# A change to a kernel

A Trainium2 kernel in raw Bass. Each change is traced through the code before it is run; then its result is given, and at the end why.

## The kernel

This version passes the check below. Parts that the changes do not touch are left out, as marked.

~~~python
from contextlib import ExitStack
import concourse.bass as bass
from concourse import mybir
F32 = mybir.dt.float32
F32R = mybir.dt.float32r
BF16 = mybir.dt.bfloat16
U32 = mybir.dt.uint32
ALU = mybir.AluOpType
ACT = mybir.ActivationFunctionType
AX_X = mybir.AxisListType.X
P = 128
EPS = 1e-5
def from_zero(value):
    return max(value, 0) if isinstance(value, int) else value
def held(engine, register, value):
    if isinstance(value, int):
        return value
    engine.reg_mov(register, value)
    return register
def gnn_moe_program(nc, x, adj, gw1, gb1, gg1, gbe1, gw2, gb2, gg2, gbe2, wg, bg, fw1, fb1, fw2, fb2, out):
    B, N, D = x.shape
    H = gw1.shape[0]
    E, _, FH = fw1.shape
    KT = N // P
    HT = H // P
    FT = FH // P
    BG = 2
    G = B // BG
    T = BG * N
    J = T // P
    PAIRS = G // 2
    LOADS = 8
# ... lines 33 to 35 left out
    with ExitStack() as ctx:
        def sb(name, shape, dt):
            return ctx.enter_context(nc.sbuf_tensor(name, shape, dt))
        def sem(name):
            return ctx.enter_context(nc.semaphore(name))
# ... lines 41 to 44 left out
        ident = sb("ident", [P, P], F32)
# ... lines 46 to 50 left out
        adj_sb = sb("adj_sb", [P, KT, N], F32)
# ... lines 52 to 58 left out
        NV = 3 * HT + 3 + E * FT + E
        vec_rows = sb("vec_rows", [P, P], F32)
        vec = sb("vec", [P, P], F32)
# ... lines 62 to 67 left out
        def column(name, k=0):
            return vec[:, names[name] + k:names[name] + k + 1]
        gw1_raw = sb("gw1_raw", [P, HT, D], F32)
        gw2_raw = sb("gw2_raw", [P, H], F32)
        gw_t = sb("gw_t", [P, 2 * HT, P], F32)
# ... lines 73 to 82 left out
        def w1(part, e, f):
            return part[:, e * FH + f * P:e * FH + (f + 1) * P]
        def w2(part, e, f):
            at = W1C + (e * FT + f) * D
            return part[:, at:at + D]
        phase_buf = sb("phase_buf", [P, 4 * T], F32)
        xln = phase_buf[:, 0:2 * T].rearrange("p (u j d) -> p u j d", u=2, j=J)
# ... lines 90 to 92 left out
        x_mv = sb("x_mv", [P, 2, J, 2], F32)
        x_var = sb("x_var", [P, 2, J], F32)
        x_rstd = sb("x_rstd", [P, 2, J], F32)
# ... lines 96 to 101 left out
        bn_scale = sb("bn_scale", [P, HT + 1], F32)
        bn_shift = sb("bn_shift", [P, HT + 1], F32)
        bn_mean_scaled = sb("bn_mean_scaled", [P, HT + 1], F32)
        at = 0
        def carve(count):
            nonlocal at
            at += count
            assert at <= G * T
            return spare[:, at - count:at]
        y_norm = carve(T)
        x_norm = carve(T).rearrange("p (j d) -> p j d", j=J)
# ... lines 113 to 126 left out
        mask_dram = nc.dram_tensor("mask_dram", (2, E * J, P), BF16).ap()
        psum = ctx.enter_context(nc.psum_tensor("psum", [P, 8, T], F32))
        agg_ps = psum[:, 0:2, :]
        h1_ps = psum[:, 2:6, :].rearrange("p (u k) t -> p u k t", u=2)
# ... lines 131 to 134 left out
        work_b = psum[:, 7, :]
# ... lines 136 to 138 left out
        vec_loaded = sem("vec_loaded")
        gw_loaded = sem("gw_loaded")
        fw_loaded = sem("fw_loaded")
        x_load = [sem(f"x_load{i}") for i in range(LOADS)]
        x_loaded = sem("x_loaded")
# ... lines 144 to 147 left out
        adj_scaled = sem("adj_scaled")
        adj_turned = sem("adj_turned")
        a_t_ready = sem("a_t_ready")
        weights_turned = sem("weights_turned")
        weights_ready = sem("weights_ready")
        wg_split = sem("wg_split")
        fw_split = sem("fw_split")
        ln_stats_step = sem("ln_stats_step")
        ln_mv_ready = sem("ln_mv_ready")
        ln_var_step = sem("ln_var_step")
        ln_rstd_ready = sem("ln_rstd_ready")
        xln_ready = sem("xln_ready")
        agg_done = sem("agg_done")
# ... lines 161 to 168 left out
        bn_ready = sem("bn_ready")
# ... lines 170 to 173 left out
        y_normed = sem("y_normed")
        y_turned = sem("y_turned")
        x2_ready = sem("x2_ready")
        x_normed = sem("x_normed")
        xt_done = sem("xt_done")
        xt_hi_ready = sem("xt_hi_ready")
        xt_lo_ready = sem("xt_lo_ready")
        gate_done = sem("gate_done")
        gate_step = sem("gate_step")
        mask_ready = sem("mask_ready")
        mask_turned = sem("mask_turned")
        mask_t_ready = sem("mask_t_ready")
# ... lines 186 to 195 left out
        out_ready = sem("out_ready")
        out_stored = [sem(f"out_stored{u}") for u in range(2)]
        block = ctx.enter_context(nc.Block())
        def group_tiles(g):
            return x_sb[:, bass.ds(g * J, J), :]
        def group_columns(buf, g):
            return buf[:, bass.ds(g * T, T)]
        @block.sync
        def _(sp):
            wait_count = ctx.enter_context(sp.register("wait_count"))
            sp.dma_start(adj_sb[:], adj.rearrange("(p k) m -> p k m", k=KT)).then_inc(adj_loaded, 16)
            per = B // LOADS
            def load_x(i):
                sp.dma_start(x_sb[:, i * per * KT:(i + 1) * per * KT, :].rearrange("p (b k) d -> p b (k d)", k=KT),
                             x_rows[:, i * per:(i + 1) * per, :]).then_inc(x_load[i], 16)
            load_x(0)
            sp.wait_ge(vec_zeroed, 1)
            for name, source in (("gb1", gb1), ("gg1", gg1), ("gbe1", gbe1), ("gb2", gb2), ("gg2", gg2), ("gbe2", gbe2)):
                rows = source.shape[0] // P
                sp.dma_start(vec_rows[names[name]:names[name] + rows, :],
                             source.rearrange("(k p) -> k p", p=P)).then_inc(vec_loaded, 16)
            sp.dma_start(vec_rows[names["fb1"]:names["fb1"] + E * FT, :],
                         fb1.rearrange("e (f p) -> (e f) p", p=P)).then_inc(vec_loaded, 16)
            sp.dma_start(vec_rows[names["fb2"]:names["fb2"] + E, :], fb2).then_inc(vec_loaded, 16)
            sp.dma_start(gw1_raw[:], gw1.rearrange("(k p) d -> p k d", p=P)).then_inc(gw_loaded, 16)
            sp.dma_start(gw2_raw[:], gw2).then_inc(gw_loaded, 16)
            for i in range(1, LOADS):
                load_x(i)
            sp.dma_start(wg_raw[:], wg).then_inc(fw_loaded, 16)
            sp.dma_start(bg_sb[:], bg.unsqueeze(0).to_broadcast([P, E])).then_inc(fw_loaded, 16)
            sp.dma_start(fw_raw[:, 0:W1C].rearrange("p (e h) -> p e h", e=E),
                         fw1.rearrange("e d h -> d e h")).then_inc(fw_loaded, 16)
            sp.dma_start(fw_raw[:, W1C:W1C + W2C].rearrange("p (e f d) -> p e f d", e=E, f=FT),
                         fw2.rearrange("e (f p) d -> p e f d", p=P)).then_inc(fw_loaded, 16)
            for i in range(LOADS):
                sp.wait_ge(x_load[i], 16)
                sp.sem_inc(x_loaded, G // LOADS)
            def spread_mask(g, i, u):
                sp.wait_ge(mask_t_ready, g + 1)
                sp.dma_start(mask_dram[u], mask_t[:]).then_inc(mask_stored, 16)
                settled = held(sp, wait_count, g * 16 + 16)
                sp.wait_ge(vec_zeroed, 1)
                sp.wait_ge(mask_stored, settled)
                sp.wait_ge(masked, from_zero((g - 1) * E))
                sp.dma_start(mask_bc[:, u].rearrange("p e t -> p (e t)"),
                             mask_dram[u].rearrange("r q -> (r q)").unsqueeze(0).to_broadcast([P, E * T])
                             ).then_inc(mask_loaded[u], 16)
            def store_out(g, u):
                settled = held(sp, wait_count, g + 1)
                sp.wait_ge(vec_zeroed, 1)
                sp.wait_ge(out_ready, settled)
                sp.dma_start(out_rows[:, bass.ds(g * BG, BG), :],
                             out_sb[:, u].rearrange("p (b k) d -> p b (k d)", k=KT)).then_inc(out_stored[u], 16)
            sp.wait_ge(fw_split, 4)
            spread_mask(0, 0, 0)
            def turn(i, first=False, last=False):
                for u in range(2):
                    g = i * 2 + u
                    if not (first and u == 0):
                        store_out(g - 1, 1 - u)
                    if not (last and u == 1):
                        spread_mask(g + 1, i, 1 - u)
# ... lines 258 to 265 left out
        def _(pool):
            wait_count = ctx.enter_context(pool.register("wait_count"))
            steps = 0
            def const(ins):
                nonlocal steps
                steps += 1
                ins.then_inc(const_ready, 1)
# ... lines 273 to 287 left out
            pool.wait_ge(const_ready, steps)
            pool.wait_ge(deg_ready, 1)
            pool.tensor_tensor(dinv[:], deg[:], minus_half[:, 0:KT], ALU.pow).then_inc(dinv_ready, 1)
            def layer_norm_rstd(n, u):
                settled = held(pool, wait_count, n + 1)
                pool.wait_ge(vec_zeroed, 1)
                pool.wait_ge(ln_mv_ready, settled)
                pool.tensor_scalar(x_var[:, u], x_mv[:, u, :, 1], EPS, None, ALU.add).then_inc(ln_var_step, 1)
                pool.wait_ge(ln_var_step, n + 1)
                pool.tensor_tensor(x_rstd[:, u], x_var[:, u], minus_half[:], ALU.pow).then_inc(ln_rstd_ready, 1)
            def batch_norm_rstd(at, mean_var, count, done):
                pool.wait_ge(bn_mv_ready, done)
                pool.tensor_scalar(bn_var[:, at:at + count], mean_var, EPS, None, ALU.add).then_inc(bn_var_step, 1)
                pool.wait_ge(bn_var_step, done)
                pool.tensor_tensor(bn_rstd[:, at:at + count], bn_var[:, at:at + count], minus_half[:, 0:count],
                                   ALU.pow).then_inc(bn_rstd_ready, 1)
            with pool.Fori(0, PAIRS) as i:
                for u in range(2):
                    layer_norm_rstd(i * 2 + u, u)
            batch_norm_rstd(0, h_mv[:, :, 1], HT, 1)
            pool.wait_ge(fw_loaded, 64)
            for a, b in ((0, W1C), (W1C, W1C + W2C)):
                pool.tensor_copy(fw_hi[:, a:b], fw_raw[:, a:b]).then_inc(fw_split, 1)
            pool.wait_ge(fw_split, 2)
            for a, b in ((0, W1C), (W1C, W1C + W2C)):
                pool.tensor_tensor(fw_lo[:, a:b], fw_raw[:, a:b], fw_hi[:, a:b].bitcast(F32),
                                   ALU.subtract).then_inc(fw_split, 1)
            batch_norm_rstd(HT, y_mv[:, 1:2], 1, 2)
            layer_norm_rstd(G, 0)
            def turn(i, last=False):
                for u in range(2):
                    g = i * 2 + u
                    for e in range(E):
                        if e == 2 and not (last and u == 1):
                            layer_norm_rstd(g + 1 + G, 1 - u)
                        if e >= 1:
                            pool.wait_ge(masked, g * E + e + 1)
                            pool.wait_ge(added, from_zero(g * (E - 1) + e - 1))
                            pool.tensor_tensor(ffn_sum[:, u], ffn_sum[:, u], y_masked[:, e % 2],
                                               ALU.add).then_inc(added, 1)
            turn(0)
            with pool.Fori(1, PAIRS - 1) as i:
# ... lines 330 to 332 left out
        def _(act):
            def evacuate_hidden(g, u):
                act.wait_ge(h1_done, g + 1)
                for k in range(HT):
                    act.activation(group_columns(h1[:, k, :], g), h1_ps[:, u, k, :], ACT.Identity,
                                   bias=column("gb1", k)).then_inc(h1_ready, 1)
            def evacuate_aggregate(g, u):
                act.wait_ge(agg_done, g + 1)
                act.copy(agg_t[:, u], agg_ps[:, u]).then_inc(agg_copied, 1)
            act.wait_ge(weights_ready, 2)
            evacuate_aggregate(0, 0)
            evacuate_aggregate(1, 1)
            evacuate_hidden(0, 0)
# ... lines 346 to 349 left out
            evacuate_hidden(G - 1, 1)
            act.wait_ge(bn_ready, 1)
            def relu(i):
                for u in range(2):
                    g = i * 2 + u
                    act.wait_ge(y_done, from_zero(g - 1))
                    for k in range(HT):
                        act.activation(h_relu[:, u, k, :], group_columns(h1[:, k, :], g), ACT.Relu,
                                       bias=bn_shift[:, k:k + 1], scale=bn_scale[:, k:k + 1]).then_inc(relu_done, 1)
            relu(0)
            with act.Fori(1, PAIRS) as i:
                relu(i)
            def split_hi_x(n, u):
                act.wait_ge(xt_done, n + 1)
                act.copy(xt_hi[:, u], work_b).then_inc(xt_hi_ready, 1)
            split_hi_x(0, 0)
            def turn(i, last=False):
                for u in range(2):
                    g = i * 2 + u
                    for e in range(E):
                        q = g * E + e
                        r = e % 2
                        for f in range(FT):
                            act.wait_ge(up_done, q * FT + f + 1)
                            if f == 0:
                                act.wait_ge(lo_done, from_zero(q - 1))
                            act.activation(hid[:, r, f, :], hid_ps[:, r, f, :], ACT.Gelu,
                                           bias=column("fb1", e * FT + f)).then_inc(gelu_done, 1)
                        act.wait_ge(gelu_done, (q + 1) * FT)
                        act.wait_ge(down_done, from_zero(q - 1))
                        act.copy(hid_hi[:, r], hid[:, r]).then_inc(hi_done, 1)
                        if e == 4 and not (last and u == 1):
                            split_hi_x(g + 1, 1 - u)
            turn(0)
            with act.Fori(1, PAIRS - 1) as i:
# ... lines 385 to 387 left out
        def _(dve):
            wait_count = ctx.enter_context(dve.register("wait_count"))
            dve.wait_ge(const_ready, 5)
            dve.wait_ge(adj_loaded, 16)
            dve.tensor_tensor(adj_sb[:], adj_sb[:], eye[:], ALU.add).then_inc(adj_step, 1)
            dve.wait_ge(adj_step, 1)
            dve.tensor_reduce(row_sum[:], adj_sb[:], AX_X, ALU.add).then_inc(adj_step, 1)
            dve.tensor_tensor(eye_adj[:], adj_sb[:], eye[:], ALU.mult).then_inc(adj_step, 1)
            dve.wait_ge(adj_step, 3)
            dve.tensor_reduce(diag[:], eye_adj[:], AX_X, ALU.add).then_inc(adj_step, 1)
            dve.wait_ge(col_sum_done, 1)
            dve.tensor_tensor(deg[:], work_a[:, 0:KT], row_sum[:], ALU.add).then_inc(adj_step, 1)
            dve.wait_ge(adj_step, 5)
            dve.tensor_tensor(deg[:], deg[:], diag[:], ALU.subtract).then_inc(deg_ready, 1)
            dve.wait_ge(weights_turned, 1)
            dve.tensor_copy(vec[:], h1_ps[:, 0, 0, 0:P]).then_inc(weights_ready, 1)
            dve.wait_ge(weights_turned, 2)
            dve.tensor_copy(gw_t[:], h1_ps[:, 0, 1, :].rearrange("p (c q) -> p c q", q=P)).then_inc(weights_ready, 1)
            def layer_norm_stats(g, n, u):
                tiles = group_tiles(g)
                for j in range(J):
                    ins = dve.bn_stats(x_stats[:, u, j, :], tiles[:, j, :])
                ins.then_inc(ln_stats_step, 1)
                settled = held(dve, wait_count, n + 1)
                dve.wait_ge(vec_zeroed, 1)
                dve.wait_ge(ln_stats_step, settled)
                for j in range(J):
                    ins = dve.bn_aggr(x_mv[:, u, j, :], x_stats[:, u, j, :])
                ins.then_inc(ln_mv_ready, 1)
            def layer_norm_apply(target, g, n, u, ready):
                dve.wait_ge(ln_rstd_ready, n + 1)
                tiles = group_tiles(g)
                for j in range(J):
                    ins = dve.tensor_scalar(target[:, j, :], tiles[:, j, :], x_mv[:, u, j, 0:1],
                                            x_rstd[:, u, j:j + 1], ALU.subtract, ALU.mult)
                ins.then_inc(ready, 1)
            def hidden_stats(g):
                settled = held(dve, wait_count, g * HT + HT)
                dve.wait_ge(vec_zeroed, 1)
                dve.wait_ge(h1_ready, settled)
                for k in range(HT):
                    ins = dve.bn_stats(h_stats[:, k, bass.ds(g, 1), :].rearrange("p a s -> p (a s)"),
                                       group_columns(h1[:, k, :], g))
                ins.then_inc(h1_counted, 1)
            dve.wait_ge(x_loaded, 1)
            layer_norm_stats(0, 0, 0)
            dve.wait_ge(dinv_ready, 1)
            for k in range(KT):
                dve.tensor_scalar(adj_sb[:, k, :], adj_sb[:, k, :], dinv[:, k:k + 1], None,
                                  ALU.mult).then_inc(adj_scaled, 1)
            dve.wait_ge(adj_turned, 1)
            for k in range(KT):
                dve.tensor_scalar(a_t[:, k, :], work_b[:, k * N:(k + 1) * N], dinv[:, k:k + 1], None,
                                  ALU.mult).then_inc(a_t_ready, 1)
            def gnn_turn(i, first=False, last=False):
                for u in range(2):
                    g = i * 2 + u
                    if not (last and u == 1):
                        settled = held(dve, wait_count, g + 2)
                        dve.wait_ge(vec_zeroed, 1)
                        dve.wait_ge(x_loaded, settled)
                        layer_norm_stats(g + 1, g + 1, 1 - u)
                    dve.wait_ge(agg_done, from_zero(g - 1))
                    layer_norm_apply(xln[:, u], g, g, u, xln_ready)
                    if not (first and u == 0):
                        hidden_stats(g - 1)
            gnn_turn(0, first=True)
            with dve.Fori(1, PAIRS - 1) as i:
                gnn_turn(i)
            gnn_turn(PAIRS - 1, last=True)
            hidden_stats(G - 1)
            def batch_norm(at, count, mean, gamma, beta, done):
                dve.wait_ge(bn_rstd_ready, done)
                c = slice(at, at + count)
                dve.tensor_tensor(bn_scale[:, c], bn_rstd[:, c], gamma, ALU.mult).then_inc(bn_step, 1)
                dve.wait_ge(bn_step, from_zero(2 * done - 1))
                dve.tensor_tensor(bn_mean_scaled[:, c], mean, bn_scale[:, c], ALU.mult).then_inc(bn_step, 1)
                dve.wait_ge(bn_step, 2 * done)
                dve.tensor_tensor(bn_shift[:, c], beta, bn_mean_scaled[:, c], ALU.subtract).then_inc(bn_ready, 1)
            dve.wait_ge(h1_counted, G)
            for k in range(HT):
# ... lines 469 to 476 left out
            with dve.Fori(0, PAIRS) as i:
                for u in range(2):
                    g = i * 2 + u
                    dve.wait_ge(y_done, g + 1)
                    dve.tensor_scalar(group_columns(y, g), y_ps[:, u], column("gb2"), None,
                                      ALU.add).then_inc(y_ready, 1)
                    settled = held(dve, wait_count, g + 1)
                    dve.wait_ge(vec_zeroed, 1)
                    dve.wait_ge(y_ready, settled)
                    dve.bn_stats(y_stats[:, bass.ds(g, 1), :].rearrange("p a s -> p (a s)"),
                                 group_columns(y, g)).then_inc(y_counted, 1)
            dve.wait_ge(y_counted, G)
            dve.bn_aggr(y_mv[:], y_stats[:].rearrange("p g s -> p (g s)")).then_inc(bn_mv_ready, 1)
            batch_norm(HT, 1, y_mv[:, 0:1], column("gg2"), column("gbe2"), 2)
            dve.wait_ge(bn_ready, 2)
            def norm_y(n):
                dve.wait_ge(y_turned, from_zero(n))
                dve.tensor_scalar(y_norm, group_columns(y, n), bn_scale[:, HT:HT + 1], bn_shift[:, HT:HT + 1],
                                  ALU.mult, ALU.add).then_inc(y_normed, 1)
            def add_residual(n, u):
                dve.wait_ge(y_turned, n + 1)
                tiles = group_tiles(n)
                dve.tensor_tensor(tiles, work_a.rearrange("p (j d) -> p j d", j=J), tiles, ALU.add).then_inc(x2_ready, 1)
                settled = held(dve, wait_count, n + 1)
                dve.wait_ge(vec_zeroed, 1)
                dve.wait_ge(x2_ready, settled)
                layer_norm_stats(n, n + G, u)
            def norm_x(n, u):
                dve.wait_ge(xt_done, from_zero(n))
                layer_norm_apply(x_norm, n, n + G, u, x_normed)
            def split_lo_x(n, u):
                dve.wait_ge(xt_hi_ready, n + 1)
                dve.tensor_tensor(xt_lo[:, u], work_b, xt_hi[:, u].bitcast(F32), ALU.subtract).then_inc(xt_lo_ready, 1)
            def pick_experts(n):
                dve.wait_ge(gate_done, n + 1)
                bias = bg_sb[:].unsqueeze(1).to_broadcast([P, J, E])
                dve.tensor_tensor(gate[:], work_a[:, 0:J * E].rearrange("p (j e) -> p j e", j=J), bias,
                                  ALU.add).then_inc(gate_step, 1)
                settled = held(dve, wait_count, n * 4 + 1)
                dve.wait_ge(vec_zeroed, 1)
                dve.wait_ge(gate_step, settled)
                for j in range(J):
                    ins = dve.max(gate_max[:, j, :], gate[:, j, :])
                ins.then_inc(gate_step, 1)
                settled = held(dve, wait_count, n * 4 + 2)
                dve.wait_ge(vec_zeroed, 1)
                dve.wait_ge(gate_step, settled)
                for j in range(J):
                    ins = dve.max_index(gate_idx[:, j, :], gate_max[:, j, :], gate[:, j, :])
                ins.then_inc(gate_step, 1)
                dve.wait_ge(gate_step, n * 4 + 3)
                for k in range(2):
                    ins = dve.tensor_tensor(picked[:, k], expert_number[:],
                                            gate_idx[:, :, k:k + 1].to_broadcast([P, J, E]), ALU.is_equal)
                ins.then_inc(gate_step, 1)
                dve.wait_ge(gate_step, n * 4 + 4)
                dve.wait_ge(mask_turned, from_zero(n))
                dve.tensor_tensor(mask[:].rearrange("p e j -> p j e"), picked[:, 0], picked[:, 1],
                                  ALU.add).then_inc(mask_ready, 1)
            def copy_mask(n):
                dve.wait_ge(mask_turned, n + 1)
                dve.wait_ge(mask_stored, from_zero(n * 16))
                dve.tensor_copy(mask_t[:], work_b[0:E * J, 0:P]).then_inc(mask_t_ready, 1)
            def mask_expert(g, e, i, u):
                q = g * E + e
                dve.wait_ge(down_done, q + 1)
                if e == 0:
                    dve.wait_ge(mask_loaded[u], i * 16 + 16)
                    dve.wait_ge(sum_turned, from_zero(g - 1))
                    target = ffn_sum[:, u]
                else:
                    dve.wait_ge(added, from_zero(g * (E - 1) + (e - 2 if e > 2 else 0)))
                    target = y_masked[:, e % 2]
                dve.scalar_tensor_tensor(out=target, in0=ffn_ps[:, e % 2], scalar=column("fb2", e),
                                         in1=mask_bc[:, u, e, :], op0=ALU.add, op1=ALU.mult).then_inc(masked, 1)
            def split_lo_hidden(g, e):
                q = g * E + e
                dve.wait_ge(hi_done, q + 1)
                dve.wait_ge(down_done, from_zero(q - 1))
                dve.tensor_tensor(hid_lo[:, e % 2], hid[:, e % 2], hid_hi[:, e % 2].bitcast(F32),
                                  ALU.subtract).then_inc(lo_done, 1)
            def finish(o, i, u):
                dve.wait_ge(sum_turned, o + 1)
                dve.wait_ge(out_stored[u], from_zero(i * 16))
                dve.tensor_tensor(out_sb[:, u], work_b.rearrange("p (j d) -> p j d", j=J), group_tiles(o),
                                  ALU.add).then_inc(out_ready, 1)
            norm_y(0)
            add_residual(0, 0)
            norm_x(0, 0)
            split_lo_x(0, 0)
            pick_experts(0)
            copy_mask(0)
            def turn(i, first=False, last=False):
                for u in range(2):
                    g = i * 2 + u
                    prepare = not (last and u == 1)
                    for e in range(E):
                        q = g * E + e
                        if e >= 2:
                            mask_expert(g, e - 2, i, u)
                        elif not (first and u == 0):
                            mask_expert(g - 1, E - 2 + e, i, 1 - u)
                        if prepare:
                            if e == 0:
                                norm_y(g + 1)
                            if e == 1:
                                add_residual(g + 1, 1 - u)
                            if e == 3:
                                norm_x(g + 1, 1 - u)
                            if e == 4:
                                split_lo_x(g + 1, 1 - u)
                            if e == 6:
                                pick_experts(g + 1)
                            if e == 7:
                                copy_mask(g + 1)
                        if e == 5 and not (first and u == 0):
                            finish(g - 1, i if u else i - 1, 1 - u)
                        split_lo_hidden(g, e)
            turn(0, first=True)
            with dve.Fori(1, PAIRS - 1) as i:
                turn(i)
# ... lines 598 to 602 left out
        def _(pe):
            def turn_tiles(target, source, count):
                for j in range(count):
                    ins = pe.transpose(target[:, j * P:(j + 1) * P], source(j), ident[:])
                return ins
# ... lines 608 to 611 left out
                    ins = pe.matmul(work_a[:, k:k + 1], adj_sb[:, l, k::KT], ones[:, 0:1],
                                    start=(l == 0), stop=(l == KT - 1))
            ins.then_inc(col_sum_done, 1)
            pe.wait_ge(vec_loaded, 8 * 16)
            pe.transpose(h1_ps[:, 0, 0, 0:P], vec_rows[:], ident[:]).then_inc(weights_turned, 1)
            pe.wait_ge(gw_loaded, 32)
            ins = turn_tiles(h1_ps[:, 0, 1, :],
                             lambda c: gw1_raw[:, c, :] if c < HT else gw2_raw[:, (c - HT) * P:(c - HT + 1) * P], 2 * HT)
            ins.then_inc(weights_turned, 1)
            pe.wait_ge(adj_scaled, KT)
            ins = turn_tiles(work_b, lambda c: adj_sb[:, c % KT, (c // KT)::KT], KT * KT)
            ins.then_inc(adj_turned, 1)
            pe.wait_ge(a_t_ready, KT)
            pe.wait_ge(weights_ready, 2)
            def aggregate(g, u):
                pe.wait_ge(xln_ready, g + 1)
                pe.wait_ge(agg_copied, from_zero(g - 1))
                for b in range(BG):
                    for k in range(KT):
                        ins = pe.matmul(agg_ps[:, u, b * N:(b + 1) * N], xln[:, u, b * KT + k, :], a_t[:, k, :],
                                        start=(k == 0), stop=(k == KT - 1))
                ins.then_inc(agg_done, 1)
            def hidden(g, u):
                pe.wait_ge(agg_copied, g + 1)
                pe.wait_ge(h1_ready, from_zero((g - 1) * HT))
                for k in range(HT):
                    ins = pe.matmul(h1_ps[:, u, k, :], gw_t[:, k, :], agg_t[:, u], start=True, stop=True)
                ins.then_inc(h1_done, 1)
# ... lines 640 to 651 left out
            def second_layer(i):
                for u in range(2):
                    g = i * 2 + u
                    pe.wait_ge(relu_done, g * HT + HT)
                    pe.wait_ge(y_ready, from_zero(g - 1))
                    for k in range(HT):
                        ins = pe.matmul(y_ps[:, u], gw_t[:, HT + k, :], h_relu[:, u, k, :],
                                        start=(k == 0), stop=(k == HT - 1))
                    ins.then_inc(y_done, 1)
            second_layer(0)
            with pe.Fori(1, PAIRS) as i:
                second_layer(i)
            def turn_y(n):
                pe.wait_ge(y_normed, n + 1)
                pe.wait_ge(gate_step, from_zero((n - 1) * 4 + 1))
                turn_tiles(work_a, lambda j: y_norm[:, j * P:(j + 1) * P], J).then_inc(y_turned, 1)
            def turn_x(n):
                pe.wait_ge(x_normed, n + 1)
                pe.wait_ge(mask_t_ready, from_zero(n))
                turn_tiles(work_b, lambda j: x_norm[:, j, :], J).then_inc(xt_done, 1)
            def gate_scores(n, u):
                pe.wait_ge(xt_lo_ready, n + 1)
                pe.wait_ge(x2_ready, n + 1)
                for j in range(J):
                    c = slice(j * P, (j + 1) * P)
                    o = work_a[:, j * E:(j + 1) * E]
                    pe.matmul(o, xt_hi[:, u, c], wg_hi[:], start=True, stop=False)
                    pe.matmul(o, xt_hi[:, u, c], wg_lo[:], start=False, stop=False)
                    ins = pe.matmul(o, xt_lo[:, u, c], wg_hi[:], start=False, stop=True)
                ins.then_inc(gate_done, 1)
            def turn_mask(n):
                pe.wait_ge(mask_ready, n + 1)
                pe.wait_ge(out_ready, from_zero(n - 1))
                pe.matmul(work_b[0:E * J, 0:P], mask[:].rearrange("p e j -> p (e j)"), ident_bf[:],
                          start=True, stop=True).then_inc(mask_turned, 1)
            def turn_sum(o, u, last=False):
                pe.wait_ge(added, (o + 1) * (E - 1))
                pe.wait_ge(xt_lo_ready, G if last else o + 2)
                turn_tiles(work_b, lambda j: ffn_sum[:, u, j * P:(j + 1) * P], J).then_inc(sum_turned, 1)
            def up(g, e, u):
                q = g * E + e
                if e == 0:
                    pe.wait_ge(xt_lo_ready, g + 1)
                pe.wait_ge(gelu_done, from_zero((q - 1) * FT))
                for f in range(FT):
                    o = hid_ps[:, e % 2, f, :]
                    pe.matmul(o, w1(fw_hi, e, f), xt_hi[:, u], start=True, stop=False)
                    pe.matmul(o, w1(fw_hi, e, f), xt_lo[:, u], start=False, stop=False)
                    pe.matmul(o, w1(fw_lo, e, f), xt_hi[:, u], start=False, stop=True).then_inc(up_done, 1)
            def down(g, e):
                q = g * E + e
                pe.wait_ge(lo_done, q + 1)
                pe.wait_ge(masked, from_zero(q - 1))
                o = ffn_ps[:, e % 2]
                for f in range(FT):
                    pe.matmul(o, w2(fw_hi, e, f), hid_hi[:, e % 2, f, :], start=(f == 0), stop=False)
                    pe.matmul(o, w2(fw_hi, e, f), hid_lo[:, e % 2, f, :], start=False, stop=False)
                    ins = pe.matmul(o, w2(fw_lo, e, f), hid_hi[:, e % 2, f, :], start=False, stop=(f == FT - 1))
                ins.then_inc(down_done, 1)
            turn_y(0)
            turn_x(0)
            pe.wait_ge(wg_split, 2)
            gate_scores(0, 0)
            turn_mask(0)
            pe.wait_ge(fw_split, 4)
            def turn(i, first=False, last=False):
                for u in range(2):
                    g = i * 2 + u
                    prepare = not (last and u == 1)
                    for e in range(E):
                        up(g, e, u)
                        if prepare:
                            if e == 1:
                                turn_y(g + 1)
                            if e == 4:
                                turn_x(g + 1)
                            if e == 5:
                                gate_scores(g + 1, 1 - u)
                        if e == 5 and not (first and u == 0):
                            turn_sum(g - 1, 1 - u)
                        if e == 7 and prepare:
                            turn_mask(g + 1)
                        if e >= 2:
                            down(g, e - 2)
                        elif not (first and u == 0):
                            down(g - 1, E - 2 + e)
# ... lines 738 to 740 left out
            turn(PAIRS - 1, last=True)
            for e in (E - 2, E - 1):
                down(G - 1, e)
            turn_sum(G - 1, 1, last=True)
_INS = ["x", "adj", "L0_gnn_W1", "L0_gnn_b1", "L0_gnn_g1", "L0_gnn_be1", "L0_gnn_W2", "L0_gnn_b2", "L0_gnn_g2",
        "L0_gnn_be2", "L0_ffn_Wg", "L0_ffn_bg", "L0_ffn_W1", "L0_ffn_b1", "L0_ffn_W2", "L0_ffn_b2"]
def kernel(**inputs):
    import numpy as _np
    import concourse.bacc as _bacc
    from concourse import mybir as _mybir
    from concourse.bass_utils import run_bass_kernel_spmd as _run
    nc = _bacc.Bacc("TRN2", target_bir_lowering=False, num_devices=1)
    arrays, args = {}, []
    for name in _INS:
        a = _np.ascontiguousarray(inputs[name])
        arrays[f"in_{name}_dram"] = a
        args.append(nc.dram_tensor(f"in_{name}_dram", a.shape, _mybir.dt.from_np(a.dtype), kind="ExternalInput").ap())
    shape = inputs["x"].shape
    out = nc.dram_tensor("out_0_dram", shape, _mybir.dt.float32, kind="ExternalOutput").ap()
    gnn_moe_program(nc, *args, out)
    r = _run(nc, [arrays], core_ids=[0])
    return r.results[0]["out_0_dram"]
~~~

## The check

Each version is built for the chip and then run in the instruction-level simulator with its race detector on. The run must end, and the outputs must be finite and agree with the reference within bounds. A version can fail by a data race, a semaphore race, a deadlock, NaN or inf, wrong values, a read of memory that it has not written, or a refusal by the build. The simulator fills memory that was never written with NaN and refuses most reads of bytes that still belong to an earlier tile. The race detector takes semaphore waits and drains, with what follows from them, as order. Queue order serves between TensorE's matmuls and transposes, except in the row-tile case below; on another engine it does not order a compute instruction's write after an earlier compute instruction's read, whatever the distance. It also counts as data races, when nothing orders them, two engines on one PSUM bank and 32-partition quadrant, reads included; two matmuls from different row tiles of one tiling mode into one bank and quadrant; and two Pool instructions in which different Q7 cores both read or both write the same 16 partitions, the cores being counted from each operand's start partition. A wait on an engine's compute instruction covers its earlier compute instructions. Most reads of SBUF or PSUM bytes last written under another tensor's name are refused, padding included.

## Change 1, to the kernel above

~~~diff
--- before.py
+++ after.py
@@ -154,6 +154,7 @@
         fw_split = sem("fw_split")
         ln_stats_step = sem("ln_stats_step")
         ln_mv_ready = sem("ln_mv_ready")
+        ln_centered = sem("ln_centered")
         ln_var_step = sem("ln_var_step")
         ln_rstd_ready = sem("ln_rstd_ready")
         xln_ready = sem("xln_ready")
@@ -209,6 +210,9 @@
                 sp.dma_start(x_sb[:, i * per * KT:(i + 1) * per * KT, :].rearrange("p (b k) d -> p b (k d)", k=KT),
                              x_rows[:, i * per:(i + 1) * per, :]).then_inc(x_load[i], 16)
             load_x(0)
+            sp.dma_start(gw1_raw[:], gw1.rearrange("(k p) d -> p k d", p=P)).then_inc(gw_loaded, 16)
+            sp.dma_start(gw2_raw[:], gw2).then_inc(gw_loaded, 16)
+            load_x(1)
             sp.wait_ge(vec_zeroed, 1)
             for name, source in (("gb1", gb1), ("gg1", gg1), ("gbe1", gbe1), ("gb2", gb2), ("gg2", gg2), ("gbe2", gbe2)):
                 rows = source.shape[0] // P
@@ -217,9 +221,7 @@
             sp.dma_start(vec_rows[names["fb1"]:names["fb1"] + E * FT, :],
                          fb1.rearrange("e (f p) -> (e f) p", p=P)).then_inc(vec_loaded, 16)
             sp.dma_start(vec_rows[names["fb2"]:names["fb2"] + E, :], fb2).then_inc(vec_loaded, 16)
-            sp.dma_start(gw1_raw[:], gw1.rearrange("(k p) d -> p k d", p=P)).then_inc(gw_loaded, 16)
-            sp.dma_start(gw2_raw[:], gw2).then_inc(gw_loaded, 16)
-            for i in range(1, LOADS):
+            for i in range(2, LOADS):
                 load_x(i)
             sp.dma_start(wg_raw[:], wg).then_inc(fw_loaded, 16)
             sp.dma_start(bg_sb[:], bg.unsqueeze(0).to_broadcast([P, E])).then_inc(fw_loaded, 16)
@@ -288,10 +290,12 @@
             pool.wait_ge(const_ready, steps)
             pool.wait_ge(deg_ready, 1)
             pool.tensor_tensor(dinv[:], deg[:], minus_half[:, 0:KT], ALU.pow).then_inc(dinv_ready, 1)
-            def layer_norm_rstd(n, u):
+            def center_tokens(target, g, n, u):
                 settled = held(pool, wait_count, n + 1)
                 pool.wait_ge(vec_zeroed, 1)
                 pool.wait_ge(ln_mv_ready, settled)
+                pool.tensor_tensor(target, group_tiles(g), x_mv[:, u, :, 0:1].to_broadcast([P, J, D]),
+                                   ALU.subtract).then_inc(ln_centered, 1)
                 pool.tensor_scalar(x_var[:, u], x_mv[:, u, :, 1], EPS, None, ALU.add).then_inc(ln_var_step, 1)
                 pool.wait_ge(ln_var_step, n + 1)
                 pool.tensor_tensor(x_rstd[:, u], x_var[:, u], minus_half[:], ALU.pow).then_inc(ln_rstd_ready, 1)
@@ -301,9 +305,14 @@
                 pool.wait_ge(bn_var_step, done)
                 pool.tensor_tensor(bn_rstd[:, at:at + count], bn_var[:, at:at + count], minus_half[:, 0:count],
                                    ALU.pow).then_inc(bn_rstd_ready, 1)
-            with pool.Fori(0, PAIRS) as i:
-                for u in range(2):
-                    layer_norm_rstd(i * 2 + u, u)
+            def center_turn(i):
+                for u in range(2):
+                    g = i * 2 + u
+                    pool.wait_ge(agg_done, from_zero(g - 1))
+                    center_tokens(xln[:, u], g, g, u)
+            center_turn(0)
+            with pool.Fori(1, PAIRS) as i:
+                center_turn(i)
             batch_norm_rstd(0, h_mv[:, :, 1], HT, 1)
             pool.wait_ge(fw_loaded, 64)
             for a, b in ((0, W1C), (W1C, W1C + W2C)):
@@ -313,13 +322,29 @@
                 pool.tensor_tensor(fw_lo[:, a:b], fw_raw[:, a:b], fw_hi[:, a:b].bitcast(F32),
                                    ALU.subtract).then_inc(fw_split, 1)
             batch_norm_rstd(HT, y_mv[:, 1:2], 1, 2)
-            layer_norm_rstd(G, 0)
+            pool.wait_ge(bn_ready, 2)
+            def norm_y(n):
+                pool.wait_ge(y_turned, from_zero(n))
+                pool.tensor_scalar(y_norm, group_columns(y, n), bn_scale[:, HT:HT + 1], bn_shift[:, HT:HT + 1],
+                                   ALU.mult, ALU.add).then_inc(y_normed, 1)
+            def norm_x(n, u):
+                pool.wait_ge(xt_done, from_zero(n))
+                center_tokens(x_norm, n, n + G, u)
+                pool.wait_ge(ln_rstd_ready, n + G + 1)
+                pool.tensor_tensor(x_norm, x_norm, x_rstd[:, u].unsqueeze(2).to_broadcast([P, J, D]),
+                                   ALU.mult).then_inc(x_normed, 1)
+            norm_y(0)
+            norm_y(1)
+            norm_x(0, 0)
+            norm_x(1, 1)
             def turn(i, last=False):
                 for u in range(2):
                     g = i * 2 + u
                     for e in range(E):
-                        if e == 2 and not (last and u == 1):
-                            layer_norm_rstd(g + 1 + G, 1 - u)
+                        if e == 1 and not last:
+                            norm_y(g + 2)
+                        if e == 5 and not last:
+                            norm_x(g + 2, u)
                         if e >= 1:
                             pool.wait_ge(masked, g * E + e + 1)
                             pool.wait_ge(added, from_zero(g * (E - 1) + e - 1))
@@ -339,6 +364,10 @@
             def evacuate_aggregate(g, u):
                 act.wait_ge(agg_done, g + 1)
                 act.copy(agg_t[:, u], agg_ps[:, u]).then_inc(agg_copied, 1)
+            act.wait_ge(weights_turned, 1)
+            act.copy(gw_t[:], h1_ps[:, 0, 1, :].rearrange("p (c q) -> p c q", q=P)).then_inc(weights_ready, 1)
+            act.wait_ge(weights_turned, 2)
+            act.copy(vec[:], h1_ps[:, 0, 0, 0:P]).then_inc(weights_ready, 1)
             act.wait_ge(weights_ready, 2)
             evacuate_aggregate(0, 0)
             evacuate_aggregate(1, 1)
@@ -378,7 +407,7 @@
                         act.wait_ge(gelu_done, (q + 1) * FT)
                         act.wait_ge(down_done, from_zero(q - 1))
                         act.copy(hid_hi[:, r], hid[:, r]).then_inc(hi_done, 1)
-                        if e == 4 and not (last and u == 1):
+                        if e == 1 and not (last and u == 1):
                             split_hi_x(g + 1, 1 - u)
             turn(0)
             with act.Fori(1, PAIRS - 1) as i:
@@ -399,10 +428,6 @@
             dve.tensor_tensor(deg[:], work_a[:, 0:KT], row_sum[:], ALU.add).then_inc(adj_step, 1)
             dve.wait_ge(adj_step, 5)
             dve.tensor_tensor(deg[:], deg[:], diag[:], ALU.subtract).then_inc(deg_ready, 1)
-            dve.wait_ge(weights_turned, 1)
-            dve.tensor_copy(vec[:], h1_ps[:, 0, 0, 0:P]).then_inc(weights_ready, 1)
-            dve.wait_ge(weights_turned, 2)
-            dve.tensor_copy(gw_t[:], h1_ps[:, 0, 1, :].rearrange("p (c q) -> p c q", q=P)).then_inc(weights_ready, 1)
             def layer_norm_stats(g, n, u):
                 tiles = group_tiles(g)
                 for j in range(J):
@@ -414,13 +439,6 @@
                 for j in range(J):
                     ins = dve.bn_aggr(x_mv[:, u, j, :], x_stats[:, u, j, :])
                 ins.then_inc(ln_mv_ready, 1)
-            def layer_norm_apply(target, g, n, u, ready):
-                dve.wait_ge(ln_rstd_ready, n + 1)
-                tiles = group_tiles(g)
-                for j in range(J):
-                    ins = dve.tensor_scalar(target[:, j, :], tiles[:, j, :], x_mv[:, u, j, 0:1],
-                                            x_rstd[:, u, j:j + 1], ALU.subtract, ALU.mult)
-                ins.then_inc(ready, 1)
             def hidden_stats(g):
                 settled = held(dve, wait_count, g * HT + HT)
                 dve.wait_ge(vec_zeroed, 1)
@@ -429,12 +447,13 @@
                     ins = dve.bn_stats(h_stats[:, k, bass.ds(g, 1), :].rearrange("p a s -> p (a s)"),
                                        group_columns(h1[:, k, :], g))
                 ins.then_inc(h1_counted, 1)
-            dve.wait_ge(x_loaded, 1)
-            layer_norm_stats(0, 0, 0)
             dve.wait_ge(dinv_ready, 1)
             for k in range(KT):
                 dve.tensor_scalar(adj_sb[:, k, :], adj_sb[:, k, :], dinv[:, k:k + 1], None,
                                   ALU.mult).then_inc(adj_scaled, 1)
+            dve.wait_ge(x_loaded, 2)
+            layer_norm_stats(0, 0, 0)
+            layer_norm_stats(1, 1, 1)
             dve.wait_ge(adj_turned, 1)
             for k in range(KT):
                 dve.tensor_scalar(a_t[:, k, :], work_b[:, k * N:(k + 1) * N], dinv[:, k:k + 1], None,
@@ -442,19 +461,21 @@
             def gnn_turn(i, first=False, last=False):
                 for u in range(2):
                     g = i * 2 + u
-                    if not (last and u == 1):
-                        settled = held(dve, wait_count, g + 2)
+                    dve.wait_ge(ln_rstd_ready, g + 1)
+                    dve.tensor_tensor(xln[:, u], xln[:, u], x_rstd[:, u].unsqueeze(2).to_broadcast([P, J, D]),
+                                      ALU.mult).then_inc(xln_ready, 1)
+                    if not last:
+                        settled = held(dve, wait_count, g + 3)
                         dve.wait_ge(vec_zeroed, 1)
                         dve.wait_ge(x_loaded, settled)
-                        layer_norm_stats(g + 1, g + 1, 1 - u)
-                    dve.wait_ge(agg_done, from_zero(g - 1))
-                    layer_norm_apply(xln[:, u], g, g, u, xln_ready)
-                    if not (first and u == 0):
-                        hidden_stats(g - 1)
+                        layer_norm_stats(g + 2, g + 2, u)
+                    if not first:
+                        hidden_stats(g - 2)
             gnn_turn(0, first=True)
             with dve.Fori(1, PAIRS - 1) as i:
                 gnn_turn(i)
             gnn_turn(PAIRS - 1, last=True)
+            hidden_stats(G - 2)
             hidden_stats(G - 1)
             def batch_norm(at, count, mean, gamma, beta, done):
                 dve.wait_ge(bn_rstd_ready, done)
@@ -489,21 +510,15 @@
             dve.bn_aggr(y_mv[:], y_stats[:].rearrange("p g s -> p (g s)")).then_inc(bn_mv_ready, 1)
             batch_norm(HT, 1, y_mv[:, 0:1], column("gg2"), column("gbe2"), 2)
             dve.wait_ge(bn_ready, 2)
-            def norm_y(n):
-                dve.wait_ge(y_turned, from_zero(n))
-                dve.tensor_scalar(y_norm, group_columns(y, n), bn_scale[:, HT:HT + 1], bn_shift[:, HT:HT + 1],
-                                  ALU.mult, ALU.add).then_inc(y_normed, 1)
             def add_residual(n, u):
                 dve.wait_ge(y_turned, n + 1)
                 tiles = group_tiles(n)
                 dve.tensor_tensor(tiles, work_a.rearrange("p (j d) -> p j d", j=J), tiles, ALU.add).then_inc(x2_ready, 1)
+                dve.wait_ge(ln_rstd_ready, n + G - 1)
                 settled = held(dve, wait_count, n + 1)
                 dve.wait_ge(vec_zeroed, 1)
                 dve.wait_ge(x2_ready, settled)
                 layer_norm_stats(n, n + G, u)
-            def norm_x(n, u):
-                dve.wait_ge(xt_done, from_zero(n))
-                layer_norm_apply(x_norm, n, n + G, u, x_normed)
             def split_lo_x(n, u):
                 dve.wait_ge(xt_hi_ready, n + 1)
                 dve.tensor_tensor(xt_lo[:, u], work_b, xt_hi[:, u].bitcast(F32), ALU.subtract).then_inc(xt_lo_ready, 1)
@@ -560,12 +575,10 @@
                 dve.wait_ge(out_stored[u], from_zero(i * 16))
                 dve.tensor_tensor(out_sb[:, u], work_b.rearrange("p (j d) -> p j d", j=J), group_tiles(o),
                                   ALU.add).then_inc(out_ready, 1)
-            norm_y(0)
             add_residual(0, 0)
-            norm_x(0, 0)
+            add_residual(1, 1)
             split_lo_x(0, 0)
             pick_experts(0)
-            copy_mask(0)
             def turn(i, first=False, last=False):
                 for u in range(2):
                     g = i * 2 + u
@@ -576,21 +589,18 @@
                             mask_expert(g, e - 2, i, u)
                         elif not (first and u == 0):
                             mask_expert(g - 1, E - 2 + e, i, 1 - u)
-                        if prepare:
-                            if e == 0:
-                                norm_y(g + 1)
-                            if e == 1:
-                                add_residual(g + 1, 1 - u)
-                            if e == 3:
-                                norm_x(g + 1, 1 - u)
-                            if e == 4:
-                                split_lo_x(g + 1, 1 - u)
-                            if e == 6:
-                                pick_experts(g + 1)
-                            if e == 7:
-                                copy_mask(g + 1)
+                        if first and u == 0 and e == 1:
+                            copy_mask(0)
+                        if e == 2 and prepare:
+                            split_lo_x(g + 1, 1 - u)
+                        if e == 4 and prepare:
+                            pick_experts(g + 1)
                         if e == 5 and not (first and u == 0):
                             finish(g - 1, i if u else i - 1, 1 - u)
+                        if e == 6 and prepare:
+                            copy_mask(g + 1)
+                        if e == 6 and not last:
+                            add_residual(g + 2, u)
                         split_lo_hidden(g, e)
             turn(0, first=True)
             with dve.Fori(1, PAIRS - 1) as i:
@@ -612,15 +622,15 @@
                     ins = pe.matmul(work_a[:, k:k + 1], adj_sb[:, l, k::KT], ones[:, 0:1],
                                     start=(l == 0), stop=(l == KT - 1))
             ins.then_inc(col_sum_done, 1)
-            pe.wait_ge(vec_loaded, 8 * 16)
-            pe.transpose(h1_ps[:, 0, 0, 0:P], vec_rows[:], ident[:]).then_inc(weights_turned, 1)
+            pe.wait_ge(adj_scaled, KT)
+            ins = turn_tiles(work_b, lambda c: adj_sb[:, c % KT, (c // KT)::KT], KT * KT)
+            ins.then_inc(adj_turned, 1)
             pe.wait_ge(gw_loaded, 32)
             ins = turn_tiles(h1_ps[:, 0, 1, :],
                              lambda c: gw1_raw[:, c, :] if c < HT else gw2_raw[:, (c - HT) * P:(c - HT + 1) * P], 2 * HT)
             ins.then_inc(weights_turned, 1)
-            pe.wait_ge(adj_scaled, KT)
-            ins = turn_tiles(work_b, lambda c: adj_sb[:, c % KT, (c // KT)::KT], KT * KT)
-            ins.then_inc(adj_turned, 1)
+            pe.wait_ge(vec_loaded, 8 * 16)
+            pe.transpose(h1_ps[:, 0, 0, 0:P], vec_rows[:], ident[:]).then_inc(weights_turned, 1)
             pe.wait_ge(a_t_ready, KT)
             pe.wait_ge(weights_ready, 2)
             def aggregate(g, u):
@@ -663,7 +673,9 @@
                 second_layer(i)
             def turn_y(n):
                 pe.wait_ge(y_normed, n + 1)
-                pe.wait_ge(gate_step, from_zero((n - 1) * 4 + 1))
+                pe.wait_ge(x2_ready, from_zero(n))
+                if not (isinstance(n, int) and n < 2):
+                    pe.wait_ge(gate_step, (n - 2) * 4 + 5)
                 turn_tiles(work_a, lambda j: y_norm[:, j * P:(j + 1) * P], J).then_inc(y_turned, 1)
             def turn_x(n):
                 pe.wait_ge(x_normed, n + 1)
@@ -671,7 +683,7 @@
                 turn_tiles(work_b, lambda j: x_norm[:, j, :], J).then_inc(xt_done, 1)
             def gate_scores(n, u):
                 pe.wait_ge(xt_lo_ready, n + 1)
-                pe.wait_ge(x2_ready, n + 1)
+                pe.wait_ge(x2_ready, min(n + 2, G) if isinstance(n, int) else n + 2)
                 for j in range(J):
                     c = slice(j * P, (j + 1) * P)
                     o = work_a[:, j * E:(j + 1) * E]
@@ -684,9 +696,14 @@
                 pe.wait_ge(out_ready, from_zero(n - 1))
                 pe.matmul(work_b[0:E * J, 0:P], mask[:].rearrange("p e j -> p (e j)"), ident_bf[:],
                           start=True, stop=True).then_inc(mask_turned, 1)
-            def turn_sum(o, u, last=False):
+            def turn_sum(o, u):
                 pe.wait_ge(added, (o + 1) * (E - 1))
-                pe.wait_ge(xt_lo_ready, G if last else o + 2)
+                if isinstance(o, int) and o == G - 1:
+                    pe.wait_ge(out_ready, G - 1)
+                elif isinstance(o, int) and o == G - 2:
+                    pe.wait_ge(mask_t_ready, G)
+                else:
+                    pe.wait_ge(xt_lo_ready, o + 3)
                 turn_tiles(work_b, lambda j: ffn_sum[:, u, j * P:(j + 1) * P], J).then_inc(sum_turned, 1)
             def up(g, e, u):
                 q = g * E + e
@@ -709,10 +726,10 @@
                     ins = pe.matmul(o, w2(fw_lo, e, f), hid_hi[:, e % 2, f, :], start=False, stop=(f == FT - 1))
                 ins.then_inc(down_done, 1)
             turn_y(0)
+            turn_y(1)
             turn_x(0)
             pe.wait_ge(wg_split, 2)
             gate_scores(0, 0)
-            turn_mask(0)
             pe.wait_ge(fw_split, 4)
             def turn(i, first=False, last=False):
                 for u in range(2):
@@ -720,16 +737,17 @@
                     prepare = not (last and u == 1)
                     for e in range(E):
                         up(g, e, u)
-                        if prepare:
-                            if e == 1:
-                                turn_y(g + 1)
-                            if e == 4:
-                                turn_x(g + 1)
-                            if e == 5:
-                                gate_scores(g + 1, 1 - u)
-                        if e == 5 and not (first and u == 0):
+                        if first and u == 0 and e == 1:
+                            turn_mask(0)
+                        if e == 1 and prepare:
+                            turn_x(g + 1)
+                        if e == 3 and prepare:
+                            gate_scores(g + 1, 1 - u)
+                        if e == 4 and not (first and u == 0):
                             turn_sum(g - 1, 1 - u)
-                        if e == 7 and prepare:
+                        if e == 4 and not last:
+                            turn_y(g + 2)
+                        if e == 6 and prepare:
                             turn_mask(g + 1)
                         if e >= 2:
                             down(g, e - 2)
@@ -741,7 +759,7 @@
             turn(PAIRS - 1, last=True)
             for e in (E - 2, E - 1):
                 down(G - 1, e)
-            turn_sum(G - 1, 1, last=True)
+            turn_sum(G - 1, 1)
 _INS = ["x", "adj", "L0_gnn_W1", "L0_gnn_b1", "L0_gnn_g1", "L0_gnn_be1", "L0_gnn_W2", "L0_gnn_b2", "L0_gnn_g2",
         "L0_gnn_be2", "L0_ffn_Wg", "L0_ffn_bg", "L0_ffn_W1", "L0_ffn_b1", "L0_ffn_W2", "L0_ffn_b2"]
 def kernel(**inputs):
~~~

### Trace

1. Hunks in order.
- New semaphore `ln_centered`.
- SP: the `gw1_raw`/`gw2_raw` loads and `load_x(1)` move ahead of the `vec_zeroed` wait; later loads start at 2.
- Pool: `layer_norm_rstd` becomes `center_tokens`, which also writes `target` (`xln[:, u]` or `x_norm`) and increments `ln_centered`.
- Pool: `center_turn` waits on `agg_done`; `norm_y` and `norm_x` move to Pool, two groups ahead (e == 1, e == 5).
- ACT: takes over the `gw_t` and `vec` copies out of `h1_ps`; `split_hi_x` moves to e == 1.
- DVE: loses those copies, `layer_norm_apply`, `norm_y`, `norm_x`. Stats run two groups ahead, `xln` is scaled in place, `add_residual` gains a `ln_rstd_ready` wait, and the turn is rescheduled.
- PE: the setup transposes are reordered; `turn_y`, `gate_scores`, `turn_sum` get new waits; prologue and turn are rescheduled around `work_a` and `work_b` (bank 7).

2. SP reorder. `vec_rows` loads still follow `sp.wait_ge(vec_zeroed, 1)`. `gw_loaded` 32 and `vec_loaded` 128 are full totals. `x_loaded` still rises only after each `x_load[i]` reaches 16, so `dve.wait_ge(x_loaded, 2)` covers groups 0 and 1. Closed.

3. Setup copies. PE now raises `weights_turned` to 1 after the weight transposes into `h1_ps[:, 0, 1]` (bank 3) and to 2 after the vector transpose into `h1_ps[:, 0, 0]` (bank 2). ACT copies `gw_t` at 1 and `vec` at 2, which matches. PE's bank 2 write may overlap ACT's bank 3 read; the banks differ. `pe.wait_ge(weights_ready, 2)` precedes `hidden`. DVE reads `column("gb2")` only after waits derived from `h1_ready`, which ACT posts after `act.wait_ge(weights_ready, 2)`. Closed.

4. Operands. The new Pool instructions touch `xln`, `x_sb`, `x_mv`, `x_rstd`, `y`, `y_norm`, `x_norm`, `bn_scale`, `bn_shift`; those whose allocation is printed are SBUF, and none is a printed slice of `psum`. All start at partition 0 with 128 partitions, so each Q7 core keeps its own 16. The ACT copies write fp32 SBUF from PSUM, which is legal.

5. First phase, `xln`. Pool at g: waits `agg_done >= g-1` (aggregate g-2 has read `xln[:, u]`), waits `ln_mv_ready >= g+1`, writes `xln[:, u]`, writes `x_var`, waits `ln_var_step`, writes `x_rstd` with `ln_rstd_ready`. Nothing waits on `ln_centered`. Does DVE read `xln` too early? `dve.wait_ge(ln_rstd_ready, g + 1)` waits on a later Pool instruction, which covers the earlier centering write. Closed.

6. `x_mv[:, u]` rewrite. `layer_norm_stats(g + 2, g + 2, u)` follows the same `ln_rstd_ready >= g+1` wait, covering Pool's reads of `x_mv`. Pool's rewrite of `x_rstd[:, u]` at g+2 follows `agg_done >= g+1`, which follows `xln_ready >= g+1`, DVE's read. Last trip: `x_loaded` peak is (G-3)+3 = G, reached. Closed.

7. Second phase, `x_rstd` and `x_norm` on Pool. `norm_x` waits `ln_rstd_ready >= n+G+1` before scaling, covering the centering write. `center_tokens` for n waits `xt_done >= n`, which follows `turn_x(n-1)`, hence `x_normed >= n`; so reads of `x_norm` and of `x_rstd` by earlier calls are ordered. `add_residual(n)` waits `ln_rstd_ready >= n+G-1`, posted in `norm_x(n-2)`, the last reader of `x_mv[:, u]`. Closed.

8. Prologue progress. PE `turn_y(0)`, then `turn_y(1)` needs `y_normed` 2 and `x2_ready` 1: Pool `norm_y(1)` needs `y_turned` 1, DVE `add_residual(0)` likewise. `turn_x(0)` needs `norm_x(0)`, needing `ln_mv_ready` G+1 from `add_residual(0)`. `gate_scores(0)` needs `xt_lo_ready` 1 and `x2_ready` 2, both from DVE's prologue. No cycle. `turn_y(1)` overwrites `work_a` after `x2_ready` 1, and `gate_scores(0)` after `x2_ready` 2.

9. Turn g = 0 on PE: `up(0,0)`, `up(0,1)`, then at e == 1 `turn_mask(0)` and `turn_x(1)`. `turn_mask(0)` needs `mask_ready` 1 from `pick_experts(0)`, which follows `split_lo_x(0)` on DVE, so the bank 7 read is covered. `turn_x(1)` needs `mask_t_ready` 1 from `copy_mask(0)` at DVE e == 1. DVE reaches it after `split_lo_hidden(0,0)`, needing `hi_done` 1, which needs only `up(0,0)`. Passes. ACT `split_hi_x(1)` at e == 1 needs `xt_done` 2, available. DVE e == 2: `mask_expert(0,0)` needs `down(0,0)` at PE e == 2, which needs `lo_done` 1. Passes.

10. Pool in turn g: its step e >= 1 waits `masked >= g*E+e+1`, that is `mask_expert(g, e)`, which DVE issues at its step e+2. `norm_x(g + 2, u)` sits at Pool e == 5, ahead of the add for e = 5, and after the add for e = 4. It waits `xt_done >= g+2` (PE e == 1, done) and `ln_mv_ready >= g+2+G+1`, from `add_residual(g+2)` at DVE e == 6. Can DVE reach that? At e == 6 DVE first runs `mask_expert(g, 4)`, needing `added >= g*(E-1)+2`, the adds for e = 1, 2: done. Then `copy_mask(g+1)` needs `turn_mask(g+1)` at PE e == 6, after `up(g,6)`, which needs `gelu_done` of q-2 experts. `add_residual(g+2)` needs `y_turned >= g+3` from `turn_y(g+2)` at PE e == 4. Pool needs the add for e = 4 first, whose `masked` comes at DVE e == 6's start. DVE e == 7 `mask_expert(g,5)` needs added +3. No cycle.

11. `turn_y(g+2)` at PE e == 4: `y_normed >= g+3` from Pool e == 1, which follows the add (g-1, E-1), whose mask is at DVE step (g, 1); fine. Gate wait with n = g+2: `(n-2)*4+5 = 4g+5 = (g+1)*4+1`, the first step of `pick_experts(g+1)`, the `work_a` read, at DVE e == 4. That needs `gate_scores(g+1)` at PE e == 3 and `down(g,2)` first, because `mask_expert(g, 2)` opens DVE's step e == 4.

12. Order on PE at e == 4: `up(g,4)`, `turn_sum(g-1)`, `turn_y(g + 2)`, and only then `down(g, e - 2)` = `down(g,2)`. Order on DVE at e == 4: `mask_expert(g, 2)` with `dve.wait_ge(down_done, q + 1)`, q = g*E+2, then `pick_experts(g + 1)`. For g = 0: PE stands in `turn_y(2)` at `gate_step >= 5`; `gate_step` is 4 after `pick_experts(0)`. DVE stands at `down_done >= 3`; PE has issued `down(0,0)` at e == 2 and `down(0,1)` at e == 3, so the count is 2. Only `pick_experts(1)` raises `gate_step`, and only `down(0,2)` raises `down_done`; each lies behind the other engine's wait. `not last` holds in `turn(0, first=True)`, and n = 2 is not below 2, so the wait is emitted. The cycle is closed on every schedule. This also corrects step 10, whose DVE e == 6 is never reached.

13. Accesses before the stall. `gate_scores(1)` at PE e == 3 writes `work_a` after `x2_ready` 3? With n = 1 the wait is `min(1+2, G)` = 3. `x2_ready` is 2 after the prologue; the third increment comes from `add_residual(2)` at DVE e == 6, which needs `y_turned` 3 from `turn_y(2)` at PE e == 4, behind this wait. PE therefore stops already at e == 3 of g = 0, earlier than step 12, provided G >= 3; `G // LOADS` with LOADS = 8 must be at least 1 for `x_loaded` to rise, so G >= 8.

14. Later places, `turn_sum` and `turn_mask(g+1)` on bank 7, are never reached. `xt_hi[:, 1]` written at ACT e == 1 of g = 0 has no earlier reader.

15. Weighing. No race was found on the path before the stall. Two waits on PE cannot be met in the first turn: `x2_ready >= 3` in `gate_scores(1)` first, `gate_step >= 5` in `turn_y(2)` behind it. Both are certain on every schedule, so the run should hang.

Verdict before the run: it deadlocks (chance of passing: 2 in 100).

### Result

The version deadlocked.

~~~text
DeadlockException: Deadlock detected!
simulate(): machine quiescent with 30 timeline(s) still parked — deadlock:
  core 0 I-100: parked on SemWait { wait: SyncWait { sync_type: semaphore, id: 157, ant_name: Some("mask_t_ready"), wait_mode: sem_ge_imm, wait_value: Some(2), wait_reg: None }, receive_overhead_ns: 0 }
  core 0 I-1672: parked on SemWait { wait: SyncWait { sync_type: semaphore, id: 165, ant_name: Some("down_done"), wait_mode: sem_ge_imm, wait_value: Some(2), wait_reg: None }, receive_overhead_ns: 11 }
  core 0 I-2580: parked on SemWait { wait: SyncWait { sync_type: semaphore, id: 148, ant_name: Some("x2_ready"), wait_mode: sem_ge_imm, wait_value: Some(3), wait_reg: None }, receive_overhead_ns: 29 }
  core 0 I-325: parked on SemWait { wait: SyncWait { sync_type: semaphore, id: 166, ant_name: Some("masked"), wait_mode: sem_ge_imm, wait_value: Some(2), wait_reg: None }, receive_overhead_ns: 8 }
  core 0 I-754: parked on SemWait { wait: SyncWait { syn
~~~

## Trying a fix

Step 13 found it: `x2_ready` 3 is PE's wait in `gate_scores(1)`; `down_done` 2 is DVE's `mask_expert(0, 1)`. Gate n>0 needs only count n+1, gate 0 two. Step 12's `gate_step` cycle lies behind it, so `turn_y` must follow `down(g, 2)`.

~~~diff
--- before.py
+++ after.py
@@ -684,5 +684,5 @@
             def gate_scores(n, u):
                 pe.wait_ge(xt_lo_ready, n + 1)
-                pe.wait_ge(x2_ready, min(n + 2, G) if isinstance(n, int) else n + 2)
+                pe.wait_ge(x2_ready, max(n + 1, 2) if isinstance(n, int) else n + 1)
                 for j in range(J):
                     c = slice(j * P, (j + 1) * P)
@@ -746,5 +746,5 @@
                         if e == 4 and not (first and u == 0):
                             turn_sum(g - 1, 1 - u)
-                        if e == 4 and not last:
+                        if e == 5 and not last:
                             turn_y(g + 2)
                         if e == 6 and prepare:
~~~

`gate_scores(1)` needs two residuals, both from the prologue, and its `xt_lo_ready` wait covers the read in `pick_experts(0)`. At e == 5, `turn_y(g + 2)` follows `down(g, 2)`, so `pick_experts(g + 1)` can raise `gate_step`; `add_residual(g + 2)` at DVE e == 6 still finds its input. The `work_a` order stays gate, then `turn_y`. The risk is a race in left-out lines or one that the hang hid; the recounted waits on `work_b`, `x_norm` and `x_mv` hold. Chance of passing: 86 in 100.

The patched version passed the check.

The run confirms that the two lines together cure the fault; neither was tested alone, and the patched version was not run on a chip. The `down_done` 2 line names no engine: ACT's wait before `hid_hi` at q = 3 asks for the same value. "`turn_y` must follow `down(g, 2)`" is too strong: moving `pick_experts` to DVE's `e == 3` would also break that cycle. The patch gives up one step of lead for `turn_y`.

## Why change 1 failed

A wait cannot be met by an increment that depends on a later instruction of the same engine, directly or through another engine's waits. This comes from the code, and it decides both cycles.

Before the change, `gate_scores` waited for `n + 1`, and `turn_y` at `e == 1` waited for a `gate_step` count that `pick_experts` had raised one group earlier, or in the prologue for the first group.

A chip would hang too (not run): the Trainium skill, "Debugging Trainium Hangs", names unsatisfiable semaphore waits as a cause of hangs.

The trace in hindsight. Step 13 decided it.

Step 10, "No cycle", is false: `add_residual(2)` at DVE `e == 6` is unreachable; step 12 withdrew it. Step 10 also miscounts the wait in `up`: `(q - 1) * FT` is the `gelu_done` count of q-1 experts, not q-2.

Step 12, "DVE stands at `down_done >= 3` ... so the count is 2", is false for this run: `down(0,1)` follows `gate_scores(1)`, so the count is 1 and DVE stops at 2. Step 13 corrected PE's stopping point but did not recount DVE's. The cycle of step 12 is real in the code but unreached; the patched version removes it by moving `turn_y`.

Step 3's bank numbers rest on unprinted shapes, and step 4 partly on left-out allocations.

To carry over. When a raw Bass change moves pipeline stages to other steps of a loop or raises a wait count, walk the prologue, the first turn, a middle turn and the last turn on each engine in program order. For every wait, check that the increments which its count needs are issued at all and that none of them depends on an instruction issued later on the waiting engine.
